# A change to a kernel

A Trainium2 kernel in raw Bass. Each change is traced through the code before it is run; then its result is given, and at the end why.

## The inputs

From the reference program:

~~~python
kernel_name = 'mk_prb_d2_jaxref_r8_6572c2'
~~~

The reference program's inputs, by name, type and shape:

~~~text
L0_attn_u: float32 [2, 1024, 256]
L0_attn_a: float32 [256]
L0_attn_b: float32 [256]
L0_attn_c: float32 [256]
L0_attn_d: float32 [256]
L0_attn_gate_w: float32 [256, 256]
L0_attn_gate_b: float32 [256]
L0_attn_d_lr_u: float32 [256, 4]
L0_attn_d_lr_v: float32 [4, 256]
L0_ffn_W_syn: float32 [1024, 256]
L0_ffn_b_syn: float32 [1024]
L0_ffn_W_out: float32 [256, 1024]
L0_ffn_b_out: float32 [256]
L0_ffn_gamma: float32 [256]
L0_ffn_beta: float32 [256]
L1_attn_Wq: float32 [2048, 256]
L1_attn_Wk: float32 [2048, 256]
L1_attn_Wv: float32 [2048, 256]
L1_attn_Wg: float32 [2048, 256]
L1_attn_Wo: float32 [256, 2048]
L1_attn_Ws1: float32 [16, 256]
L1_attn_Ws2: float32 [1024, 16]
L1_attn_bs2: float32 [1024]
L1_attn_g_norm_weight: float32 [128]
L1_ffn_lut: float32 [16]
L1_ffn_gate_idx: int32 [688, 256]
L1_ffn_up_idx: int32 [688, 256]
L1_ffn_down_idx: int32 [256, 688]
~~~

## The kernel

This version passes the check below. Parts that the changes do not touch are left out, as marked.

~~~python
from contextlib import ExitStack
import numpy as np
import concourse.bass as bass
from concourse import mybir
F32 = mybir.dt.float32
BF16 = mybir.dt.bfloat16
F16 = mybir.dt.float16
I32 = mybir.dt.int32
ALU = mybir.AluOpType
ACT = mybir.ActivationFunctionType
AX = mybir.AxisListType
P = 128
# ... lines 13 to 17 left out
HEADS, DK, M = 16, 128, 64
GH = 4
GROUPS = HEADS // GH
HD = HEADS * DK
NSYN = 1024
KN = NSYN // P
TOPK = max(1, int(NSYN * (1.0 - 0.9)))
ROUNDS = (TOPK + 7) // 8
INTER = 688
KI = (INTER + P - 1) // P
LAST = INTER - (KI - 1) * P
LUT = 16
LN_EPS = 1e-5
CLAMP = 32.0
QK_SCALE = float(DK) ** -0.5
LOW = -3.0e38
LUT_AT = (0, KD * INTER, 2 * KD * INTER)
LUT_END = LUT_AT[2] + KI * D
# ... lines 36 to 47 stand in the diff
X_SCALE = 512.0
W_TOP = 2.0 ** 14
BLOCKS = 8
W_FIRST = ((2, 6), (1, 5), (0, 4), (3, 7))
VZ = GZ = 7
def reached(eng, sem, tile, per_tile, nth):
    value = tile * per_tile + nth
    if isinstance(value, int) and value <= 0:
        return
    eng.wait_ge(sem, value)
def unit(eng, sem, tile, group, nth=1, per_unit=1):
    reached(eng, sem, tile, GROUPS * per_unit, group * per_unit + nth)
def slot(head):
    return 2 * (1 - head % 2) + head // 2
def o_slot(head):
    return 2 * (head % 2) + head // 2
def build(nc, a, out):
    with ExitStack() as ctx:
        def sb(name, shape, dt=F32):
            return ctx.enter_context(nc.sbuf_tensor(name, shape, dt))
        def sem(name):
            return ctx.enter_context(nc.semaphore(name))
        bank = ctx.enter_context(nc.psum_tensor("bank", [P, 8, 512], F32))
# ... lines 71 to 74 left out
        ws2 = sb("ws2", [17, HEADS * M])
# ... lines 76 to 86 left out
        ident = sb("ident", [P, P])
# ... lines 88 to 94 left out
        s_qk = sb("s_qk", [P, HEADS * M])
        s_v = sb("s_v", [P, HEADS // 2, DK])
        csum = sb("csum", [P, HEADS * M])
# ... lines 98 to 128 left out
        qkT = cut(1024)
        v_sb = cut(1024).rearrange("p (b n) -> p b n", b=2)
        es = cut(512).rearrange("p (b n) -> p b n", b=2)
        esT = cut(512).rearrange("p (b n) -> p b n", b=2)
        enz = cut(256)
        am = cut(512)
        wm = cut(512)
        ox = cut(256)
        pr = cut(256)
        pT = cut(256)
        osq = cut(512)
        o_sb = cut(512)
        ogT = cut(512)
        sg = cut(1024).rearrange("p (b n) -> p b n", b=2)
        small = sb("small", [P, 6, GH])
# ... lines 144 to 177 left out
        diag = [x.bitcast(BF16).rearrange("p (k n) -> p k n", k=LUT)
                for x in (s_qk[:, :], s_v[:, :, :].rearrange("p h n -> p (h n)"), csum[:, :])]
# ... lines 180 to 185 left out
        ld_misc = sem("ld_misc")
        ld_gate = sem("ld_gate")
        ld_syn = sem("ld_syn")
        ld_w = [sem(f"ld_w{n}") for n in range(BLOCKS)]
        ld_o = sem("ld_o")
        ld_lut = sem("ld_lut")
        st_xy = sem("st_xy")
        v_stat = sem("v_stat")
        g_rstd = sem("g_rstd")
        v_xn = sem("v_xn")
        t_xn = sem("t_xn")
        c_xn = sem("c_xn")
        t_gate = sem("t_gate")
        c_gate = sem("c_gate")
        v_ug = sem("v_ug")
# ... lines 201 to 206 stand in the diff
        z_hi = sem("z_hi")
        c_rope = sem("c_rope")
        g_lo = sem("g_lo")
        v_lo = sem("v_lo")
        c_hi = sem("c_hi")
        v_scale = sem("v_scale")
        t_max = sem("t_max")
        c_sq = sem("c_sq")
        g_diag = sem("g_diag")
        c_wo = sem("c_wo")
        ld_ident = sem("ld_ident")
        v_idx = sem("v_idx")
        v_deff = sem("v_deff")
        t_y = sem("t_y")
# ... lines 221 to 238 left out
        z_sb = sem("z_sb")
# ... lines 240 to 264 left out
        v_sg = sem("v_sg")
        p_qkT = sem("p_qkT")
        c_qkT = sem("c_qkT")
        p_cs = sem("p_cs")
        c_cs = sem("c_cs")
        v_enz = sem("v_enz")
        p_esT = sem("p_esT")
        c_esT = sem("c_esT")
        p_a = sem("p_a")
        v_a = sem("v_a")
        p_ok = sem("p_ok")
        p_su = sem("p_su")
        v_su = sem("v_su")
        v_soft = sem("v_soft")
        c_soft = sem("c_soft")
        p_pT = sem("p_pT")
        c_pT = sem("c_pT")
        p_w2 = sem("p_w2")
# ... lines 283 to 291 stand in the diff
        p_s2 = sem("p_s2")
        v_s2 = sem("v_s2")
        p_wo = sem("p_wo")
        v_fin = sem("v_fin")
        p_gate = sem("p_gate")
        p_up = sem("p_up")
        c_fth = sem("c_fth")
        v_f = sem("v_f")
        st_out = sem("st_out")
        block = ctx.enter_context(nc.Block())
        def apart(eng):
            eng.sem_inc(spare, 1)
        def tiles(eng, step):
            for g in range(GROUPS):
# ... lines 306 to 322 left out
        def _(sp):
# ... lines 324 to 326 left out
            sp.dma_start(ident[:], a["ident"]).then_inc(ld_ident, 16)
# ... lines 328 to 381 left out
            def step(i, g):
                now, nxt, prv, prv2, tile1, tile2 = parts(i, g)
                if g == 0 and tile2:
# ... lines 385 to 390 left out
                if g == 2 and tile2:
# ... lines 392 to 400 left out
        def _(pe):
            def mm(o, lhsT, rhs, start, stop):
                return pe.matmul(o, lhsT, rhs, start=start, stop=stop)
            def l0_xnT(j):
                reached(pe, z_xn, j, 1, 1)
                for k in range(KD):
                    ins = pe.transpose(bank[:, 5, k * P:(k + 1) * P], xn[:, k * P:(k + 1) * P], ident[:])
                ins.then_inc(z_t, 1)
            def l0_z(j):
                reached(pe, z_part, j, 5, 5)
                for c in range(2):
# ... lines 412 to 414 left out
                    for s in range(3):
                        for k in range(KD):
                            ins = mm(bank[:, Z_BANKS[c], :], x_part[:, s, k * P:(k + 1) * P], t_syn[:, k, c * 512:(c + 1) * 512], n == 0, n == 5)
                            n += 1
                    ins.then_inc(z_mm, 1)
            def l0_hT(j):
                reached(pe, z_hid, j, 1, 1)
                for n in range(KN):
                    ins = pe.transpose(bank[:, 5 + n // 4, (n % 4) * P:(n % 4 + 1) * P], zw[:, n * P:(n + 1) * P], ident[:])
                ins.then_inc(z_hT, 1)
            def l0_out(j):
                reached(pe, z_hc, j, 1, 1)
                for n in range(KN):
                    ins = mm(bank[:, 3, 0:D], hT[:, n, :], t_out[:, n, :], n == 0, n == KN - 1)
                ins.then_inc(z_out, 1)
            def l0_xT(j):
                reached(pe, z_v, j, VZ, VZ)
                for k in range(KD):
                    ins = pe.transpose(bank[:, 3, k * P:(k + 1) * P], norm[:, k * P:(k + 1) * P], ident[:])
                ins.then_inc(z_x2t, 1)
            pe.wait_ge(ld_ident, 32)
            for n in range(8):
                k, q = n // 4, n % 4
                for t in range(4):
                    pe.wait_ge(v_xn, 4 * q + t + 1)
                    ins = pe.transpose(bank[:, n, t * P:(t + 1) * P], xn_all[:, 4 * q + t, k * P:(k + 1) * P], ident[:])
# ... lines 441 to 444 left out
            mm(bank[:, 7, 0:2], ones_m, scales[:, 0:2], True, True).then_inc(t_tern, 1)
            pe.wait_ge(ld_gate, 64)
            for n in range(8):
# ... lines 448 to 450 left out
                for k in range(KD):
                    ins = mm(bank[:, n, :], gate_wT[:, k, e * P:(e + 1) * P], xnT_all[:, k, c * 512:(c + 1) * 512], k == 0, k == KD - 1)
                ins.then_inc(t_gate, 1)
            def table(*steps):
                for m in steps:
# ... lines 456 to 464 left out
                    for s in range(3):
                        for c in range(3):
                            lo, hi = c * 512, min(w, (c + 1) * 512)
                            ins = mm(bank[:, first + c, 0:hi - lo], diag[s][:, k, :], hot[:, k % 2, lo:hi],
                                     k == 0 and s == 0, k == LUT - 1 and s == 2)
                    ins.then_inc(t_hot, 1)
            def y_back(*pairs):
                for n in pairs:
                    if n > 1:
                        pe.wait_ge(v_xy, n - 1)
                    for t in range(2):
                        tile = 2 * n + t
                        for k in range(KD):
                            pe.wait_ge(v_scan, Y_STEPS * (2 * (tile // SEQ_TILES) + k + 1))
                            ins = pe.transpose(bank[:, 6 + n % 2, t * D + k * P:t * D + (k + 1) * P], ys[:, k, tile * P:(tile + 1) * P], ident[:])
# ... lines 480 to 483 left out
            for k in range(KD):
                ins = mm(bank[0:4, 3, 0:NB], lr_u[:, k, :], u_sum[:, k, :], k == 0, k == KD - 1)
            ins.then_inc(t_lr, 1)
            pe.wait_ge(c_lr, 1)
            for k in range(KD):
                ins = mm(bank[:, 4, k * NB:(k + 1) * NB], lr_v[:, k * P:(k + 1) * P], r42, True, True)
# ... lines 490 to 494 left out
            reached(pe, z_sb, 0, 2, 2)
# ... lines 496 to 505 left out
            mm(bank[:, 4, 0:BLOCKS], ones_m, w_sq, True, True).then_inc(t_max, 1)
# ... lines 507 to 520 left out
            def project(o, m, g):
                n = 0
                for xs, ws in ((0, 0), (0, 1), (1, 0)):
                    for k in range(KD):
                        b = KD * m + k
                        ins = mm(o, x_f16[:, xs, k * P:(k + 1) * P], w_f16[:, b // 4 * 4 + (b + 1) % 4, ws, g * 512:(g + 1) * 512], n == 0, n == 5)
                        n += 1
                return ins
            def step(i, g):
                now, nxt, prv, prv2, tile1, tile2 = parts(i, g)
                n1, p1, p2 = (g + 1) % GROUPS, (g - 1) % GROUPS, (g - 2) % GROUPS
                if now:
                    unit(pe, g_rope, i, g, 2, 2)
                    for h in range(2 * GH):
                        ins = pe.transpose(bank[:, h // GH, (h % GH) * P:(h % GH + 1) * P], qk[:, h * P:(h + 1) * P], ident[:])
                    ins.then_inc(p_qkT, 1)
                    unit(pe, c_es, i, g)
                    if g == 0:
                        reached(pe, reset_qk, i, 2, 2)
                    if g == 2 and tile1:
                        reached(pe, z_v, i + 1, VZ, 1)
                    mm(bank[:, 3, 0:256], tri[:], es[:, g % 2, :], True, False)
                    mm(bank[:, 3, 0:256], last_row[:], csum[:, g * 256:(g + 1) * 256], False, True).then_inc(p_cs, 1)
                if prv:
                    unit(pe, v_soft, i, g - 1, N_SOFT, N_SOFT)
                    unit(pe, v_s2, i, g - 2)
                    if g == 1 and tile2:
                        reached(pe, z_c, i + 2, 1, 1)
# ... lines 549 to 565 stand in the diff
                    reached(pe, v_f, i, V_F, 0)
                    for c in range(KI):
                        r = P if c < KI - 1 else LAST
                        ins = mm(bank[:, 2, 0:D], f_th[0:r, c, :], w_down[0:r, c, :], False, False)
                    ins.then_inc(p_down, 1)
                if g == 0 and now:
                    ffn(w_gate, 0, p_gate)
                if g == 3 and now:
                    ffn(w_up, 0, p_up)
                if now:
                    unit(pe, v_sg, i, g)
# ... lines 577 to 584 stand in the diff
                    if p2 == 0:
                        reached(pe, v_fin, i, 1, 0)
                    for h in range(GH):
# ... lines 588 to 600 stand in the diff
                    for k in range(KD):
                        ins = mm(bank[0:16, 3, 0:P], ws1[:, k, :], xT[:, k, :], k == 0, k == KD - 1)
                    ins.then_inc(p_s1, 1)
                if nxt:
                    if g == 0:
                        reached(pe, v_f, i, V_F, V_F // 2)
                    if g == 3:
                        reached(pe, v_f, i, V_F, V_F)
                    project(bank[:, 0, :], 0, n1)
                    project(bank[:, 1, :], 1, n1).then_inc(p_qk, 1)
                if now:
                    unit(pe, v_a, i, g)
                    unit(pe, v_su, i, g - GROUPS)
                    for h in range(GH):
                        s = (GH * g + h) * M
# ... lines 616 to 621 stand in the diff
                    ins.then_inc(p_su, 1)
                if prv:
                    unit(pe, v_w2, i, g - 1)
                    unit(pe, v_s2, i, g - 1 - GROUPS)
                    if g == 1:
                        reached(pe, reset_v, i, 1, 1)
                    if now:
                        unit(pe, c_v, i, g)
                    else:
                        unit(pe, c_v, i, g - 1)
                    for h in range(GH):
                        lo, q, w = (h % 2) * M, h // 2, slot(h) * P
                        o = bank[:, 6 + h % 2, q * P:(q + 1) * P]
                        mm(o, wm[:, w:w + P], v_sb[:, p1 % 2, h * P:(h + 1) * P], True, False)
                        ins = mm(o, pT[lo:lo + M, q * P:(q + 1) * P], s_v[lo:lo + M, 2 * p1 + q, :], False, True)
                    ins.then_inc(p_o, 1)
                if nxt:
                    if g == 3:
                        reached(pe, c_s1, i + 1, 1, 1)
# ... lines 641 to 647 stand in the diff
                        unit(pe, v_su, i, g)
                    for h in range(GH):
                        lo, q = (h % 2) * M, h // 2
                        ins = mm(bank[lo:lo + M, 5, q * P:(q + 1) * P], es[:, p1 % 2, h * M:(h + 1) * M], v_sb[:, p1 % 2, h * P:(h + 1) * P], True, True)
                    ins.then_inc(p_s2, 1)
                if nxt:
                    if now:
# ... lines 655 to 661 stand in the diff
                if g == 0 and tile2:
                    if prv:
                        unit(pe, v_s2, i, g - 1)
                    else:
                        unit(pe, v_su, i, g)
# ... lines 667 to 673 stand in the diff
                        unit(pe, c_v, i, g + 1)
                        l0_z(i + 2)
                    if tile1:
                        unit(pe, v_sc, i, g + 1)
                        l0_out(i + 1)
            def ffn(w, first, done):
                for c in range(KI):
                    r = P if c < KI - 1 else LAST
                    for k in range(KD):
                        ins = mm(bank[0:r, first + c // 3, (c % 3) * P:(c % 3 + 1) * P], w[:, k, c * P:c * P + r], xT[:, k, :], k == 0, k == KD - 1)
                ins.then_inc(done, 1)
            step(0, -1)
            tiles(pe, step)
        @block.scalar
        def _(act):
            def copy(o, i_, scale=1.0):
                return act.activation(o, i_, ACT.Copy, scale=scale)
            for n in range(8):
                act.wait_ge(t_xn, n + 1)
                copy(xnT_all[:, n // 4, (n % 4) * 512:(n % 4 + 1) * 512], bank[:, n, :]).then_inc(c_xn, 1)
            act.wait_ge(ld_gate, 64)
            act.activation(aa, cols[:, 0, :], ACT.Tanh).then_inc(c_aa, 1)
            for n in range(8):
                e = n // 4
                act.wait_ge(t_gate, n + 1)
                act.activation(ug[:, e, (n % 4) * 512:(n % 4 + 1) * 512], bank[:, n, :], ACT.Sigmoid,
                               bias=cols[:, 4, e:e + 1]).then_inc(c_gate, 1)
            act.wait_ge(t_lr, 1)
            copy(r42, bank[0:4, 3, 0:NB]).then_inc(c_lr, 1)
            def l0_xnT(j):
                reached(act, z_t, j, 1, 1)
                reached(act, z_part, j, 5, 0)
                copy(xnT[:], bank[:, 5, 0:D]).then_inc(z_c, 1)
            def l0_hT(j):
                reached(act, z_hT, j, 1, 1)
                copy(hT, bank[:, 5:7, :]).then_inc(z_hc, 1)
            def l0_xT(j):
                reached(act, z_x2t, j, 1, 1)
                reached(act, p_up, j, 1, 0)
                copy(xT[:], bank[:, 3, 0:D]).then_inc(z_x2, 1)
                unit(act, p_g, j, 0, 0)
                unit(act, p_v, j, 0, 0)
                copy(x_f16[:, 0, :], bank[:, 3, 0:D], X_SCALE).then_inc(z_hi, 1)
            def table(n):
                at, w = LUT_PARTS[n]
                act.wait_ge(t_hot, LUT * (n + 1))
                for c in range(3):
                    lo, hi = c * 512, min(w, (c + 1) * 512)
                    copy(w_lut[:, at + lo:at + hi], bank[:, (0 if n % 2 == 0 else 3) + c, 0:hi - lo], 0.5 if n == 2 else 1.0).then_inc(c_lut, 1)
            def squares(done, *blocks):
                for n, b in enumerate(blocks, done):
# ... lines 725 to 728 left out
                    act.activation(arena[:, 1024:3072], src, ACT.Square, accum_out=w_sq[:, b:b + 1]).then_inc(c_sq, 1)
# ... lines 730 to 736 left out
            def w_high(n):
                for b in W_FIRST[n]:
# ... lines 739 to 741 left out
                    if b < 4:
                        act.activation(w_f16[:, (b + 1) % 4, 0, :], src, ACT.Copy, scale=w_scale).then_inc(c_hi, 1)
                    else:
                        act.activation(src, src, ACT.Copy, scale=w_scale).then_inc(c_scaled, 1)
                        act.wait_ge(c_scaled, n + 1)
                        copy(w_f16[:, 4 + (b + 1) % 4, 0, :], src).then_inc(c_hi, 1)
            act.wait_ge(v_scale, 8)
            w_high(0)
            w_high(1)
            act.activation(rope_tab[:], rope_tab[:], ACT.Copy, scale=unscale).then_inc(c_rope, 1)
            l0_hT(0)
            w_high(2)
            act.wait_ge(ld_o, 16)
            wo_flat = wo[:, :, :].rearrange("p h n -> p (h n)")
            act.activation(wo_flat, wo_flat, ACT.Copy, scale=half_norm).then_inc(c_wo, 1)
            w_high(3)
            table(2)
            l0_xT(0)
            def step(i, g):
                now, nxt, prv, prv2, tile1, tile2 = parts(i, g)
                p1 = (g - 1) % GROUPS
                if now:
# ... lines 764 to 784 stand in the diff
                    for r, b, lo, w, k0 in F_PARTS:
                        act.activation(f_th[0:r, k0:k0 + w // P, :].rearrange("p k t -> p (k t)"), bank[0:r, b, lo:lo + w],
                                       ACT.Tanh, scale=0.5).then_inc(c_fth, 1)
                if g == 3 and tile1:
                    l0_xT(i + 1)
                if (g == 3 and tile1) or g == -1:
# ... lines 791 to 805 stand in the diff
                    unit(act, p_v, i, g + 1)
                    unit(act, p_s2, i, g - 1)
                    act.activation(v_sb[:, (g + 1) % 2, :], bank[:, 7, :], ACT.Copy, scale=unscale).then_inc(c_v, 1)
                if g == 1 and tile1:
# ... lines 810 to 816 stand in the diff
            step(0, -1)
            tiles(act, step)
        @block.vector
        def _(dve):
            tt, ts, stt = dve.tensor_tensor, dve.tensor_scalar, dve.scalar_tensor_tensor
            def l0_xn(j):
                reached(dve, l_x, j, 16, 16)
                reached(dve, z_t, j, 1, 0)
                reached(dve, z_xnb, j, 1, 0)
                ts(xn[:], x_in[:], mean1[:, bass.ds(j, 1), 0:1].rearrange("p a b -> p (a b)"), rstd1[:, bass.ds(j, 1)], ALU.subtract, ALU.mult).then_inc(z_xn, 1)
            def l0_zsb(j):
                reached(dve, z_hid, j, 1, 0)
                for c in range(2):
                    reached(dve, z_mm, j, 2, c + 1)
                    stt(z[:, c * 512:(c + 1) * 512], bank[:, Z_BANKS[c], :], scales[:, 2:3], b_syn[:, c * 512:(c + 1) * 512], ALU.mult, ALU.add).then_inc(z_sb, 1)
            def l0_top(j, steps):
                for n in steps:
                    r, strike = n // 2, n % 2
                    if n == 0:
                        reached(dve, z_sb, j, 2, 2)
                    else:
                        reached(dve, z_top, j, N_TOP, n)
# ... lines 839 to 847 left out
            def l0_hidden(j):
                reached(dve, z_top, j, N_TOP, N_TOP - 1)
                k = TOPK - 8 * (ROUNDS - 1) - 1
                ts(thr[:], top8[:, (ROUNDS - 1) % 2, k:k + 1], 0.0, None, ALU.max).then_inc(z_top, 1)
                reached(dve, z_top, j, N_TOP, N_TOP)
                stt(zw, z, thr[:, 0:1], z, ALU.is_ge, ALU.mult).then_inc(z_hid, 1)
            def l0_norm(j, part):
                par = j % 2
                if part == 0:
# ... lines 857 to 859 left out
                    stt(norm[:], bank[:, 3, 0:D], scales[:, 3:4], xn_b[:], ALU.mult, ALU.add).then_inc(z_v, 1)
# ... lines 861 to 865 left out
                elif part == 1:
                    reached(dve, z_g, j, GZ, 2)
                    ts(norm[:], norm[:], mv[:, 0, 0:1], rs[:, 0, 1:2], ALU.subtract, ALU.mult).then_inc(z_v, 1)
# ... lines 869 to 876 left out
                else:
                    reached(dve, z_g, j, GZ, 7)
                    x = x1[:, bass.ds(par, 1), :].rearrange("p a d -> p (a d)")
                    ts(norm[:], x, mv[:, 1, 0:1], rs[:, 1, 1:2], ALU.subtract, ALU.mult).then_inc(z_v, 1)
# ... lines 881 to 891 left out
            dve.tensor_copy(ident_b[:], ident[:]).then_inc(v_const, 1)
            dve.tensor_copy(lut_b[:, 0, :], lut[:, 0, :]).then_inc(v_lut, 1)
            for s in (1, 2):
                dve.wait_ge(v_lut, 2 * s - 1)
                tt(lut[:, s, :], lut[:, s - 1, :], lut_b[:, s - 1, :], ALU.subtract).then_inc(v_lut, 1)
# ... lines 897 to 899 left out
            for t in range(TILES):
                ts(xn_all[:, t, :], x_all[:, t, :], mean1[:, t, 0:1], rstd1[:, t:t + 1], ALU.subtract, ALU.mult).then_inc(v_xn, 1)
# ... lines 902 to 904 left out
            dve.tensor_reduce(scales[:, 0:1], syn_flat, AX.X, ALU.add, apply_absolute_value=True).then_inc(v_tern, 1)
            dve.tensor_reduce(scales[:, 1:2], out_flat, AX.X, ALU.add, apply_absolute_value=True).then_inc(v_tern, 1)
            dve.wait_ge(t_tern, 1)
            ts(scales[:, 2:4], bank[:, 7, 0:2], 1.0 / (NSYN * D), None, ALU.mult).then_inc(v_tern, 1)
            dve.wait_ge(v_tern, 3)
            ts(scales[:, 4:6], scales[:, 2:4], 1e-8, 0.5, ALU.add, ALU.mult).then_inc(v_tern, 1)
            dve.wait_ge(v_tern, 4)
            ts(scales[:, 6:8], scales[:, 4:6], -1.0, None, ALU.mult).then_inc(v_tern, 1)
# ... lines 913 to 915 left out
            stt(t_syn[:, :, :].rearrange("p k n -> p (k n)"), syn_flat, scales[:, 4:5], tern_tmp, ALU.is_gt, ALU.subtract).then_inc(v_tern, 1)
# ... lines 917 to 919 left out
            stt(out_flat, out_flat, scales[:, 5:6], tern_tmp, ALU.is_gt, ALU.subtract).then_inc(v_tern, 1)
# ... lines 921 to 934 left out
            for n in range(4):
# ... lines 936 to 938 left out
                tt(r, r, xnT_all[:, e, s * T:(s + 1) * T], ALU.mult).then_inc(v_ug, 1)
# ... lines 940 to 942 left out
            dve.tensor_reduce(u_sum, ug.rearrange("p k (s t) -> p k s t", s=NB), AX.X, ALU.add).then_inc(v_ug, 1)
# ... lines 944 to 947 left out
            dve.reciprocal(col_t[:, 1, :], col_t[:, 0, :]).then_inc(v_ug, 1)
            dve.wait_ge(v_ug, 7)
            tt(col_t[:, 2, :], aa, col_t[:, 1, :], ALU.mult).then_inc(v_ug, 1)
            tt(col_t[:, 3, :], cols[:, 1, :], cols[:, 2, :], ALU.mult).then_inc(v_ug, 1)
# ... lines 952 to 955 left out
            for s in range(NB):
                for e in range(KD):
# ... lines 958 to 961 left out
                    ts(b_r, u_r, col_t[:, 3, e:e + 1], None, ALU.mult).then_inc(v_scan, 1)
                    dve.wait_ge(v_scan, n + 1)
                    ts(b_r[:, 0:1], b_r[:, 0:1], col_t[:, 2, e:e + 1], None, ALU.mult).then_inc(v_scan, 1)
                    one_hot(m)
                    dve.wait_ge(v_scan, n + 2)
                    dve.tensor_tensor_scan(y_r, aa[:, e:e + 1].to_broadcast([P, T]), b_r, 0.0, ALU.mult, ALU.add).then_inc(v_scan, 1)
                    one_hot(m + 1)
                    if n == 0:
                        dve.wait_ge(t_lr, 2)
                        stt(d_eff, bank[:, 4, 0:KD * NB].rearrange("p (k s) -> p k s", k=KD), 1.0 / (T * 4.0),
                            cols[:, 3, :, None].to_broadcast([P, KD, NB]), ALU.mult, ALU.add).then_inc(v_deff, 1)
                        dve.wait_ge(v_deff, 1)
                    dve.wait_ge(v_scan, n + 3)
                    stt(y_r, u_r, d_eff[:, e, s:s + 1], y_r, ALU.mult, ALU.add).then_inc(v_scan, 1)
# ... lines 976 to 980 left out
                    if s == 1:
                        for q in range(4 * e, 4 * e + 4):
                            dve.wait_ge(t_y, q + 1)
                            r = x_all[:, 2 * q:2 * q + 2, :].rearrange("p t d -> p (t d)")
                            tt(r, r, bank[:, 6 + q % 2, :], ALU.add).then_inc(v_xy, 1)
            dve.tensor_copy(idx_b[2], idx_i[:, LUT_AT[2]:LUT_END]).then_inc(v_idx, 1)
            def w_low(n):
# ... lines 988 to 990 left out
                hi, lo = (w_f16[:, (b + 1) % 4, q, :] for q in range(2))
                stt(lo, src, w_scale, hi, ALU.mult, ALU.subtract).then_inc(v_lo, 1)
            def x_low(j):
                reached(dve, z_hi, j, 1, 1)
                stt(x_f16[:, 1, :], bank[:, 3, 0:D], X_SCALE, x_f16[:, 0, :], ALU.mult, ALU.subtract).then_inc(z_lo, 1)
            for n in range(N_TOP - 1):
# ... lines 997 to 1000 left out
                if n == LUT + 7:
                    dve.wait_ge(t_max, 1)
                    dve.tensor_reduce(w_sum, bank[:, 4, 0:BLOCKS], AX.X, ALU.add).then_inc(v_scale, 1)
# ... lines 1004 to 1008 left out
                    dve.reciprocal(w_inv, w_pow).then_inc(v_scale, 1)
                    ts(w_scale, w_pow, W_TOP, None, ALU.mult).then_inc(v_scale, 1)
                    dve.wait_ge(v_scale, 4)
                    ts(unscale, w_inv, 1.0 / (W_TOP * X_SCALE), None, ALU.mult).then_inc(v_scale, 1)
                    dve.wait_ge(v_scale, 6)
                    ts(half_unscale, unscale, 0.5, None, ALU.mult).then_inc(v_scale, 1)
                    dve.wait_ge(v_scale, 7)
                    tt(half_norm, gnorm[:, 0:1], half_unscale, ALU.mult).then_inc(v_scale, 1)
            one_hot(*range(LUT + N_TOP - 1, LUT + TOP0_AT))
# ... lines 1018 to 1029 left out
            x_low(0)
            l0_top(1, range(6, TOP_FIRST))
            def renew(i, states, done):
# ... lines 1033 to 1035 left out
                if isinstance(i, int):
                    if i % SEQ_TILES == 0:
                        zero()
                    else:
                        dve.sem_inc(done, len(states))
                else:
# ... lines 1042 to 1044 left out
                    with dve.Else():
                        dve.sem_inc(done, len(states))
            def rope(i, g):
# ... lines 1048 to 1050 left out
                cos = rope_now[:, None, None, 0:64].to_broadcast([P, 2 * GH, 2, 64])
                sin = rope_now[:, None, None, 64:128].to_broadcast([P, 2 * GH, 2, 64])
                tt(t1.rearrange("p (h a m) -> p h a m", a=2, m=64), v, cos, ALU.mult).then_inc(v_rope, 1)
                tt(t2.rearrange("p (h a m) -> p h a m", a=2, m=64), v[:, :, ::-1, :], sin, ALU.mult).then_inc(v_rope, 1)
            def heads(x, n):
                return x.rearrange("p (h m) -> p h m", h=GH)
            def over(x, n):
                return x[:, :, None].to_broadcast([P, GH, n])
            def step(i, g):
                now, nxt, prv, prv2, tile1, tile2 = parts(i, g)
                p1 = (g - 1) % GROUPS
                j, top = None, []
                if (g in (2, 3) and tile2) or (g in (0, 1) and tile1):
                    j, top = i + (2 if g in (2, 3) else 1), list(range(*TOP_OF[g]))
                def some(n):
                    l0_top(j, top[:n])
                    del top[:n]
                if g == -1:
                    j, top = 1, list(range(TOP_FIRST, TOP_OF[3][1]))
                if g == 2 and tile1:
                    l0_norm(i + 1, 0)
                if g == 2 and tile2:
# ... lines 1073 to 1082 stand in the diff
                        f = f_th[0:r, k0:k0 + w // P, :].rearrange("p k t -> p (k t)")
                        stt(f, f, 1.0, bank[0:r, b, lo:lo + w], ALU.add, ALU.mult).then_inc(v_f, 1)
                if g == 3 and now:
                    for n, (r, b, lo, w, k0) in enumerate(F_PARTS):
                        reached(dve, p_up, i, 1, 1)
                        reached(dve, v_f, i, V_F, 3)
                        f = f_th[0:r, k0:k0 + w // P, :].rearrange("p k t -> p (k t)")
                        tt(f, f, bank[0:r, b, lo:lo + w], ALU.mult).then_inc(v_f, 1)
                if now:
# ... lines 1092 to 1109 stand in the diff
                    if g in (3, -1):
                        reached(dve, rope_ld, i + 1 if g == 3 else i, 1, 1)
                    rope(i, g + 1)
                if now:
                    unit(dve, p_su, i, g)
                    s = s_qk[:, g * 256:(g + 1) * 256]
# ... lines 1116 to 1126 stand in the diff
                    renew(i + 1, [s_qk[:], csum[:]], reset_qk)
                if g == 2 and tile1:
                    l0_norm(i + 1, 1)
                if prv:
                    unit(dve, p_s2, i, g - 1)
                    s = s_v[:, 2 * p1:2 * p1 + 2, :]
                    tt(s, s, bank[:, 5, 0:256].rearrange("p (q n) -> p q n", q=2), ALU.add).then_inc(v_s2, 1)
                if nxt:
                    unit(dve, p_s, i, g + 1)
# ... lines 1136 to 1174 stand in the diff
                if g == 2 and tile1:
                    l0_norm(i + 1, 3)
                if g == -1:
                    dve.wait_ge(t_hot, 3 * LUT)
                    renew(0, [s_qk[:], csum[:]], reset_qk)
                some(len(top))
            step(0, -1)
            tiles(dve, step)
        @block.gpsimd
        def _(pool):
            tt, ts = pool.tensor_tensor, pool.tensor_scalar
            pool.wait_ge(v_stat, 2 * TILES)
            pool.wait_ge(v_const, 1)
            ts(rstd1[:], mean1[:, :, 1], LN_EPS, None, ALU.add).then_inc(g_rstd, 1)
            pool.wait_ge(g_rstd, 1)
            tt(rstd1[:], rstd1[:], half_neg[:], ALU.pow).then_inc(g_rstd, 1)
            def l0_parts(j):
                reached(pool, z_c, j, 1, 1)
                reached(pool, z_mm, j, 2, 0)
                for n in range(5):
# ... lines 1195 to 1199 left out
                    else:
                        ins = tt(xnT[:], xnT[:], x_part[:, n // 2, :], ALU.subtract)
                    ins.then_inc(z_part, 1)
            def l0_xnb(j):
                reached(pool, z_xn, j, 1, 1)
                reached(pool, z_v, j, VZ, 1 - VZ)
                tt(xn_b[:], xn[:], rows[:, 0, :], ALU.add).then_inc(z_xnb, 1)
            def l0_norm(j, part):
                par = j % 2
                n = 0 if part == 0 else 5
                if part != 1:
# ... lines 1211 to 1213 left out
                    ts(rs[:, q, 0:1], mv[:, q, 1:2], LN_EPS, None, ALU.add).then_inc(z_g, 1)
                    reached(pool, z_g, j, GZ, n + 1)
                    tt(rs[:, q, 1:2], rs[:, q, 0:1], half_neg[:, 0:1], ALU.pow).then_inc(z_g, 1)
                else:
                    reached(pool, z_v, j, VZ, 4)
                    tt(norm[:], norm[:], rows[:, 1, :], ALU.mult).then_inc(z_g, 1)
                    reached(pool, z_g, j, GZ, 3)
                    tt(norm[:], norm[:], rows[:, 2, :], ALU.add).then_inc(z_g, 1)
# ... lines 1222 to 1225 left out
                    tt(x, norm[:], xy_in[:], ALU.add).then_inc(z_g, 1)
            pool.wait_ge(v_lut, 5)
            pool.wait_ge(v_const, 4)
            for s in range(3):
                tt(diag[s], ident_b[:, None, :].to_broadcast([P, LUT, P]), lut_b[:, s, :, None].to_broadcast([P, LUT, P]), ALU.mult).then_inc(g_diag, 1)
# ... lines 1231 to 1235 left out
            tt(w_root, w_sum, half_neg[:, 0:1], ALU.pow).then_inc(g_root, 1)
            for n in range(4):
# ... lines 1238 to 1240 left out
                hi, lo = (w_f16[:, 4 + (b + 1) % 4, q, :] for q in range(2))
                tt(lo, src, hi, ALU.subtract).then_inc(g_lo, 1)
# ... lines 1243 to 1249 left out
            def step(i, g):
                now, nxt, prv, prv2, tile1, tile2 = parts(i, g)
                if g == -1:
                    rope_rows(0)
                if g == 3 and tile1:
                    unit(pool, v_rope, i, g, 2, 2)
                    apart(pool)
                    rope_rows(i + 1)
                if g == 1 and tile2:
                    l0_parts(i + 2)
                if g == 2 and tile1:
                    l0_norm(i + 1, 0)
                if nxt:
                    unit(pool, v_rope, i, g + 1, 2, 2)
                    unit(pool, p_su, i, g)
                    tt(half(qk, 0), half(t1, 0), half(t2, 0), ALU.subtract).then_inc(g_rope, 1)
# ... lines 1266 to 1273 stand in the diff
                    unit(pool, g_r, i, g - 1, 1, 2)
                    tt(small[:, 5, :], small[:, 3, :], half_neg[:, 0:GH], ALU.pow).then_inc(g_r, 1)
                if g == 2 and tile1:
                    l0_norm(i + 1, 2)
                if g == 2 and tile2:
                    l0_xnb(i + 2)
            step(0, -1)
            tiles(pool, step)
_OUT = (TILES * P, D)
def kernel(**inputs):
    import numpy as _np
    import concourse.bacc as _bacc
    from concourse import mybir as _mybir
    from concourse.bass_utils import run_bass_kernel_spmd as _run
# ... lines 1288 to 1292 left out
    inv = _np.float32(1.0) / _np.float32(10000.0) ** (_np.arange(0, DK, 2, dtype=_np.float32) / _np.float32(DK))
# ... lines 1294 to 1297 left out
    arrays = {
        "u": arr("L0_attn_u").reshape(TILES * P, D),
        "ident": _np.eye(P, dtype=_np.float32),
# ... lines 1301 to 1304 left out
        "gnorm": arr("L1_attn_g_norm_weight").reshape(DK, 1),
# ... lines 1306 to 1322 left out
        "bs2": arr("L1_attn_bs2").reshape(1, HEADS * M),
# ... lines 1324 to 1334 left out
~~~

## The check

Each version is built for the chip and then run in the instruction-level simulator with its race detector on. The run must end, and the outputs must be finite and agree with the reference within bounds. A version can fail by a data race, a semaphore race, a deadlock, NaN or inf, wrong values, a read of memory that it has not written, or a refusal by the build. The simulator fills memory that was never written with NaN and refuses most reads of bytes that still belong to an earlier tile.

## Change 1, to the kernel above

~~~diff
--- before.py
+++ after.py
@@ -36,12 +36,12 @@
 ARENA = 12544
 MISC = 11
 Y_STEPS = 4
-N_SOFT = 7
+N_SOFT = 4
 N_TOP = 2 * ROUNDS
 LUT_PARTS = ((0, KD * INTER), (KD * INTER, KD * INTER), (2 * KD * INTER, KI * D))
 F_PARTS = ((P, 0, 0, 3 * P, 0), (P, 1, 0, 2 * P, 3), (LAST, 1, 2 * P, P, KI - 1))
 V_F = 2 * len(F_PARTS)
-TOP_OF = {2: (0, 6), 3: (6, 14), 0: (14, 21), 1: (21, N_TOP - 1)}
+TOP_OF = {2: (0, 6), 3: (6, 14), 0: (14, 22), 1: (22, N_TOP - 1)}
 TOP_FIRST = 8
 TOP0_AT = 27
 Z_BANKS = (7, 6)
@@ -201,6 +201,8 @@
         t_lr = sem("t_lr")
         c_lr = sem("c_lr")
         v_scan = sem("v_scan")
+        g_pr = sem("g_pr")
+        g_osg = sem("g_osg")
         c_scaled = sem("c_scaled")
         g_root = sem("g_root")
         z_lo = sem("z_lo")
@@ -283,9 +285,7 @@
         v_w2 = sem("v_w2")
         p_o = sem("p_o")
         c_o = sem("c_o")
-        v_oss = sem("v_oss")
         g_r = sem("g_r")
-        v_og4 = sem("v_og4")
         v_og = sem("v_og")
         p_ogT = sem("p_ogT")
         c_ogT = sem("c_ogT")
@@ -549,17 +549,9 @@
                     for h in range(2):
                         ins = pe.transpose(bank[:, 5, h * P:(h + 1) * P], pr[:, h * P:(h + 1) * P], ident[:])
                     ins.then_inc(p_pT, 1)
-                if prv2:
-                    unit(pe, v_og, i, g - 2)
-                    if g == 2 and tile2:
-                        reached(pe, z_sb, i + 2, 2, 2)
-                    for h in range(GH):
-                        ins = pe.transpose(bank[:, 6, h * P:(h + 1) * P], o_sb[:, o_slot(h) * P:(o_slot(h) + 1) * P], ident[:])
-                    ins.then_inc(p_ogT, 1)
                 if now:
-                    unit(pe, c_cs, i, g)
                     for h in range(2):
-                        ins = pe.transpose(bank[:, 3, h * P:(h + 1) * P], es[:, g % 2, h * P:(h + 1) * P], ident[:])
+                        ins = pe.transpose(bank[:, 5, (2 + h) * P:(3 + h) * P], es[:, g % 2, h * P:(h + 1) * P], ident[:])
                     ins.then_inc(p_esT, 1)
                     unit(pe, c_qkT, i, g, 2, 2)
                 if g == 0 and has_before(i):
@@ -577,8 +569,25 @@
                     for h in range(GH):
                         ins = mm(bank[:, 4, h * P:(h + 1) * P], qkT[:, 512 + h * P:512 + (h + 1) * P], qkT[:, h * P:(h + 1) * P], True, True)
                     ins.then_inc(p_a, 1)
+                if prv2:
+                    unit(pe, v_og, i, g - 2)
+                    if now:
+                        unit(pe, c_cs, i, g)
+                    for h in range(GH):
+                        ins = pe.transpose(bank[:, 3, h * P:(h + 1) * P], o_sb[:, o_slot(h) * P:(o_slot(h) + 1) * P], ident[:])
+                    ins.then_inc(p_ogT, 1)
+                if prv:
+                    unit(pe, c_pT, i, g - 1)
+                    if now:
+                        unit(pe, c_esT, i, g)
+                    if g == 2 and tile2:
+                        reached(pe, z_sb, i + 2, 2, 2)
+                    for h in range(GH):
+                        lo, q = (h % 2) * M, h // 2
+                        ins = mm(bank[:, 6 - h % 2, q * P:(q + 1) * P], esT[lo:lo + M, p1 % 2, q * P:(q + 1) * P], pT[lo:lo + M, q * P:(q + 1) * P], True, True)
+                    ins.then_inc(p_w2, 1)
                 if g == 3 and tile1:
-                    unit(pe, c_esT, i, g)
+                    unit(pe, c_ogT, i, g - 2)
                     l0_xT(i + 1)
                 if prv2:
                     unit(pe, c_ogT, i, g - 2)
@@ -588,13 +597,6 @@
                         ins = mm(bank[:, 2, 0:D], ogT[:, h * P:(h + 1) * P], wo[:, GH * p2 + h, :],
                                  p2 == 0 and h == 0, p2 == GROUPS - 1 and h == GH - 1)
                     ins.then_inc(p_wo, 1)
-                if prv:
-                    unit(pe, c_pT, i, g - 1)
-                    unit(pe, c_ogT, i, g - 2)
-                    for h in range(GH):
-                        lo, q = (h % 2) * M, h // 2
-                        ins = mm(bank[:, 6 - h % 2, q * P:(q + 1) * P], esT[lo:lo + M, p1 % 2, q * P:(q + 1) * P], pT[lo:lo + M, q * P:(q + 1) * P], True, True)
-                    ins.then_inc(p_w2, 1)
                 if (g == 3 and tile1) or g == -1:
                     reached(pe, z_x2, i + 1 if g == 3 else i, 1, 1)
                     reached(pe, z_lo, i + 1 if g == 3 else i, 1, 1)
@@ -616,6 +618,7 @@
                         mm(bank[:, 4, h * M:(h + 1) * M], am[:, h * P:(h + 1) * P], es[:, g % 2, h * M:(h + 1) * M], True, False)
                         ins = mm(bank[:, 4, h * M:(h + 1) * M], qkT[:, h * P:(h + 1) * P], s_qk[:, s:s + M], False, True)
                     ins.then_inc(p_ok, 1)
+                    unit(pe, c_esT, i, g)
                     unit(pe, v_w2, i, g - 1)
                     for h in range(GH):
                         ins = mm(bank[:, 5, h * M:(h + 1) * M], qk[:, 512 + h * P:512 + (h + 1) * P], es[:, g % 2, h * M:(h + 1) * M], True, True)
@@ -641,7 +644,8 @@
                     elif g == -1:
                         reached(pe, c_s1, i, 1, 1)
                     else:
-                        unit(pe, c_esT, i, g)
+                        unit(pe, c_cs, i, g)
+                        unit(pe, c_ogT, i, g - 2)
                     mm(bank[:, 3, 0:256], s16[:], ws2[:, n1 * 256:(n1 + 1) * 256], True, True).then_inc(p_s, 1)
                 if prv:
                     if now:
@@ -655,7 +659,7 @@
                         unit(pe, v_soft, i, g, 1, N_SOFT)
                     project(bank[:, 4, :], 3, n1).then_inc(p_g, 1)
                     if prv:
-                        unit(pe, c_o, i, g - 1, 2, 2)
+                        unit(pe, c_o, i, g - 1, 1, 5)
                     if g == -1:
                         reached(pe, z_sb, 1, 2, 2)
                     project(bank[:, 7, :], 2, n1).then_inc(p_v, 1)
@@ -667,7 +671,7 @@
                     l0_xnT(i + 2)
                 if g == 1:
                     if tile1:
-                        unit(pe, c_o, i, g - 1, 2, 2)
+                        unit(pe, c_o, i, g - 1, 1, 5)
                         unit(pe, v_s2, i, g - 1)
                         l0_hT(i + 1)
                     if tile2:
@@ -764,21 +768,23 @@
                     unit(act, p_qkT, i, g)
                     unit(act, p_ok, i, g - 1)
                     copy(qkT[:, 0:512], bank[:, 0, :]).then_inc(c_qkT, 1)
+                    copy(qkT[:, 512:1024], bank[:, 1, :]).then_inc(c_qkT, 1)
                     unit(act, p_cs, i, g)
                     copy(csum[:, g * 256:(g + 1) * 256], bank[:, 3, 0:256]).then_inc(c_cs, 1)
-                    copy(qkT[:, 512:1024], bank[:, 1, :]).then_inc(c_qkT, 1)
                 if prv:
                     unit(act, p_pT, i, g - 1)
                     unit(act, p_o, i, g - 2)
+                    if now:
+                        unit(act, p_esT, i, g)
                     copy(pT, bank[:, 5, 0:256]).then_inc(c_pT, 1)
+                if now:
+                    unit(act, p_esT, i, g)
+                    unit(act, p_w2, i, g - 2)
+                    copy(esT[:, g % 2, :], bank[:, 5, 256:512]).then_inc(c_esT, 1)
                 if prv2:
                     unit(act, p_ogT, i, g - 2)
                     unit(act, p_wo, i, g - 3)
-                    copy(ogT, bank[:, 6, :]).then_inc(c_ogT, 1)
-                if now:
-                    unit(act, p_esT, i, g)
-                    unit(act, p_w2, i, g - 2)
-                    copy(esT[:, g % 2, :], bank[:, 3, 0:256]).then_inc(c_esT, 1)
+                    copy(ogT, bank[:, 3, :]).then_inc(c_ogT, 1)
                 if g == 0 and now:
                     reached(act, p_gate, i, 1, 1)
                     reached(act, p_down, i, 1, 0)
@@ -791,15 +797,22 @@
                     reached(act, p_s1, i + 1 if g == 3 else i, 1, 1)
                     unit(act, p_s, i, g)
                     copy(s16[0:16, :], bank[0:16, 3, 0:P]).then_inc(c_s1, 1)
-                if now:
-                    unit(act, v_soft, i, g, 3, N_SOFT)
-                    act.activation(ox, ox, ACT.Exp).then_inc(c_soft, 1)
                 if prv:
                     unit(act, p_o, i, g - 1)
-                    unit(act, v_oss, i, g - 2)
                     unit(act, p_ogT, i, g - 2)
-                    act.activation(osq, bank[:, 6:8, 0:256], ACT.Square).then_inc(c_o, 1)
+                    unit(act, g_r, i, g - 2, 1, 2)
+                    unit(act, c_o, i, g - 2, 5, 5)
                     copy(o_sb, bank[:, 6:8, 0:256]).then_inc(c_o, 1)
+                if now:
+                    unit(act, v_soft, i, g, 2, N_SOFT)
+                    for h in range(GH):
+                        x = ox[:, h * M:(h + 1) * M]
+                        act.activation(x, x, ACT.Exp, bias=small[:, 0, h:h + 1], scale=-1.0, accum_out=small[:, 1, h:h + 1]).then_inc(c_soft, 1)
+                if prv:
+                    unit(act, c_o, i, g - 1, 1, 5)
+                    for w in range(GH):
+                        act.activation(osq[:, w * P:(w + 1) * P], o_sb[:, w * P:(w + 1) * P], ACT.Square,
+                                       accum_out=small[:, 4, w:w + 1]).then_inc(c_o, 1)
                 if nxt:
                     unit(act, v_sc, i, g + 1)
                     act.activation(es[:, (g + 1) % 2, :], es[:, (g + 1) % 2, :], ACT.Exp).then_inc(c_es, 1)
@@ -810,7 +823,7 @@
                     l0_hT(i + 1)
                 if nxt:
                     unit(act, p_g, i, g + 1)
-                    unit(act, v_og, i, g - 1)
+                    unit(act, g_osg, i, g - 1)
                     act.activation(sg[:, (g + 1) % 2, :], bank[:, 4, :], ACT.Tanh, scale=half_unscale).then_inc(c_th, 1)
                 if g == 0 and tile2:
                     l0_xnT(i + 2)
@@ -1073,10 +1086,6 @@
                     l0_zsb(i + 2)
                 if g == 0 and tile2:
                     l0_xn(i + 2)
-                if now:
-                    unit(dve, c_cs, i, g)
-                    unit(dve, v_soft, i, g - 1, N_SOFT, N_SOFT)
-                    dve.reciprocal(enz, csum[:, g * 256:(g + 1) * 256]).then_inc(v_enz, 1)
                 if g == 0 and now:
                     for n, (r, b, lo, w, k0) in enumerate(F_PARTS):
                         reached(dve, c_fth, i, 3, 3)
@@ -1092,18 +1101,22 @@
                     unit(dve, p_a, i, g)
                     unit(dve, p_ok, i, g - 1)
                     tt(heads(am, P), heads(bank[:, 4, :], P), tri[:, None, :].to_broadcast([P, GH, P]), ALU.mult).then_inc(v_a, 1)
-                if g == 3 and tile1:
-                    x_low(i + 1)
                 if prv:
                     unit(dve, p_w2, i, g - 1)
                     unit(dve, p_o, i, g - 2)
                     tt(wm.rearrange("p (b q t) -> p b q t", b=2, q=2), bank[:, 5:7, 0:256].rearrange("p b (q t) -> p b q t", q=2),
                        tri[:, None, None, :].to_broadcast([P, 2, 2, P]), ALU.mult).then_inc(v_w2, 1)
+                if g == 3 and tile1:
+                    x_low(i + 1)
                 if g == 1 and has_before(i):
                     reached(dve, p_wo, i, GROUPS, 0)
                     reached(dve, st_out, i - 1, 16, 0)
                     x = x1[:, bass.ds((i + 1) % 2, 1), :].rearrange("p a d -> p (a d)")
                     tt(o_fin[:], x, bank[:, 2, 0:D], ALU.add).then_inc(v_fin, 1)
+                if now:
+                    unit(dve, c_cs, i, g)
+                    unit(dve, v_soft, i, g - 1, N_SOFT, N_SOFT)
+                    dve.reciprocal(enz, csum[:, g * 256:(g + 1) * 256]).then_inc(v_enz, 1)
                 if g >= 0:
                     some(2)
                 if nxt:
@@ -1116,11 +1129,9 @@
                     tt(s, s, bank[:, 5, 0:256], ALU.add).then_inc(v_su, 1)
                     unit(dve, p_ok, i, g)
                     unit(dve, v_enz, i, g)
-                    stt(ox, bank[:, 4, 0:256], QK_SCALE, enz, ALU.mult, ALU.mult).then_inc(v_soft, 1)
+                    stt(ox, bank[:, 4, 0:256], -QK_SCALE, enz, ALU.mult, ALU.mult).then_inc(v_soft, 1)
                     unit(dve, v_soft, i, g, 1, N_SOFT)
-                    dve.tensor_reduce(small[:, 0, :], heads(ox, M), AX.X, ALU.max).then_inc(v_soft, 1)
-                    unit(dve, v_soft, i, g, 2, N_SOFT)
-                    tt(heads(ox, M), heads(ox, M), over(small[:, 0, :], M), ALU.subtract).then_inc(v_soft, 1)
+                    dve.tensor_reduce(small[:, 0, :], heads(ox, M), AX.X, ALU.min).then_inc(v_soft, 1)
                 if g == 3 and tile1:
                     reached(dve, p_ok, i, GROUPS, GROUPS)
                     reached(dve, c_cs, i, GROUPS, GROUPS)
@@ -1136,39 +1147,27 @@
                     unit(dve, c_es, i, g)
                     unit(dve, p_s2, i, g - 1)
                     ts(es[:, (g + 1) % 2, :], bank[:, 3, 0:256], -CLAMP, CLAMP, ALU.max, ALU.min).then_inc(v_sc, 1)
+                some(1)
                 if g == 1 and tile1:
-                    some(2)
+                    some(len(top))
                     l0_hidden(i + 1)
-                if prv:
-                    unit(dve, c_o, i, g - 1, 1, 2)
-                    dve.tensor_reduce(small[:, 4, :], heads(osq, DK), AX.X, ALU.add).then_inc(v_oss, 1)
                 if now:
-                    unit(dve, c_soft, i, g)
-                    dve.tensor_reduce(small[:, 1, :], heads(ox, M), AX.X, ALU.add).then_inc(v_soft, 1)
-                    unit(dve, v_soft, i, g, 4, N_SOFT)
+                    unit(dve, c_soft, i, g, GH, GH)
                     dve.reciprocal(small[:, 2, :], small[:, 1, :]).then_inc(v_soft, 1)
-                    tt(ox, ox, enz, ALU.mult).then_inc(v_soft, 1)
-                    unit(dve, v_soft, i, g, 6, N_SOFT)
-                    unit(dve, p_pT, i, g - 1)
-                    tt(heads(pr, M), heads(ox, M), over(small[:, 2, :], M), ALU.mult).then_inc(v_soft, 1)
+                    unit(dve, v_soft, i, g, 3, N_SOFT)
+                    unit(dve, g_pr, i, g)
+                    tt(heads(pr, M), heads(pr, M), over(small[:, 2, :], M), ALU.mult).then_inc(v_soft, 1)
                 if g == 2 and tile1:
                     l0_norm(i + 1, 2)
-                if prv:
-                    unit(dve, g_r, i, g - 1, 2, 2)
-                    unit(dve, v_sg, i, g - 1)
-                    unit(dve, c_o, i, g - 1, 2, 2)
-                    for h in range(GH):
-                        w = o_slot(h)
-                        o = o_sb[:, w * P:(w + 1) * P]
-                        ins = stt(o, o, small[:, 5, w:w + 1], sg[:, p1 % 2, h * P:(h + 1) * P], ALU.mult, ALU.mult)
-                        ins.then_inc(v_og4, 1)
-                    unit(dve, v_og4, i, g - 1, 4, 4)
-                    dve.sem_inc(v_og, 1)
                 some(1)
                 if nxt:
                     unit(dve, c_th, i, g + 1)
                     r = sg[:, (g + 1) % 2, :]
                     stt(r, r, 1.0, bank[:, 4, :], ALU.add, ALU.mult).then_inc(v_sg, 1)
+                if prv:
+                    unit(dve, g_r, i, g - 1, 2, 2)
+                    unit(dve, g_osg, i, g - 1)
+                    tt(heads(o_sb, P), heads(o_sb, P), over(small[:, 5, :], P), ALU.mult).then_inc(v_og, 1)
                 if g == 0 and now:
                     reached(dve, v_s2, i, GROUPS, 0)
                     renew(i, [s_v[:]], reset_v)
@@ -1266,8 +1265,15 @@
                     tt(half(qk, 1), half(t1, 1), half(t2, 1), ALU.add).then_inc(g_rope, 1)
                 if g == 2 and tile1:
                     l0_norm(i + 1, 1)
+                if now:
+                    unit(pool, c_soft, i, g, GH, GH)
+                    unit(pool, p_pT, i, g - 1)
+                    tt(pr, ox, enz, ALU.mult).then_inc(g_pr, 1)
                 if prv:
-                    unit(pool, v_oss, i, g - 1)
+                    unit(pool, c_o, i, g - 1, 5, 5)
+                    unit(pool, v_sg, i, g - 1)
+                    o = o_sb.rearrange("p (b q n) -> p b q n", b=2, q=2)
+                    tt(o, o, sg[:, (g - 1) % 2, :].rearrange("p (q b n) -> p b q n", b=2, q=2), ALU.mult).then_inc(g_osg, 1)
                     unit(pool, v_og, i, g - 2)
                     apart(pool)
                     ts(small[:, 3, :], small[:, 4, :], 1.0 / DK, LN_EPS, ALU.mult, ALU.add).then_inc(g_r, 1)
~~~

### Trace

1. Hunks in order.
- Constants: `N_SOFT` 7→4; `TOP_OF` splits at 22.
- Semaphores: `g_pr`, `g_osg` added; `v_oss`, `v_og4` removed.
- PE: `es` transposes move to bank 5, columns 256:512; `o_sb` transposes to bank 3, after `p_a`; `p_w2` (banks 6, 5) moves earlier; waits before `l0_xT`, `p_su`, `p_s` change; `c_o` counts 5 per unit.
- ACT: second `qkT` copy earlier; `esT` from bank 5, `ogT` from bank 3; `o_sb` copy, four Exp and four Square with `accum_out`; Tanh waits `g_osg`.
- DVE: `enz` reciprocal and `x_low` later; negated scale with min; `some()` calls change; one `o_sb` multiply.
- Pool: new `tt(pr, ox, enz)` and `o_sb` times `sg`.

2. Counts. `v_soft` per unit: stt 1, min 2, reciprocal 3, `pr` multiply 4, equal to `N_SOFT`. `c_soft` rises 4, waited `GH, GH` by DVE and Pool. `c_o`: copy 1, squares 2..5. For i=0, g=1, Pool waits 5; for i=1, g=0 it waits 20-5+5=20, the end of unit 3. One engine raises each, and the Trainium skill, "PSUM — Partial Sum Buffer", gives the ScalarE and VectorE queues as strict FIFO and ties an engine-attached increment to completion. Each value names one instruction.

3. Top-k. `TOPK`=102, `ROUNDS`=13, `N_TOP`=26. g=0 runs steps 14..21. g=1 holds 22..24: `some(2)`, `some(1)`, then `some(len(top))` with nothing left. `l0_hidden` waits `z_top` 25, which those 25 steps supply. With `j=None` the list is empty and nothing is emitted.

4. Bank 5. Can PE write columns 256:512 while ACT copies `pT` from 0:256? The same skill page counts disjoint columns of one bank as a collision. The added `if now: unit(act, p_esT, i, g)` before the `pT` copy closes it. Earlier readers: `v_s2(g-2)` is waited directly, `v_su(g-1)` precedes `v_soft(g-1)`=4, `z_c` is waited at g=1, and `l0_out` waits `z_hc` before step 2 begins. At i=0, g=0 the `prv` waits are absent; step -1 waited `z_sb` for tile 1, downstream of `z_c`, and `c_es` follows `table(2)` and `l0_hT(0)` on ACT. `p_w2` then waits `c_pT(g-1)` and `c_esT(g)`; `p_su` waits `c_esT(g)` and `v_w2(g-1)`.

5. Bank 6. `p_w2` lost its `c_ogT` wait, but `ogT` no longer passes through this bank. Once the steps are full, at any g but 2, the last reader is the `o_sb` copy of unit g-2; `v_og(g-2)`, waited just above, depends on `g_osg`, which depends on `c_o`=5. At g=2 DVE's `l0_zsb` read is covered by the moved `reached(pe, z_sb, i + 2, 2, 2)`. Banks 6 and 7 now have one ACT reader, so `c_o, 1, 5` suffices before `p_v` and `l0_hT`.

6. Bank 3. Sequence per step: `p_cs`, `c_cs`, `o_sb` transposes (wait `c_cs(g)`), `c_ogT`, then `p_s` (waits `c_cs(g)`, `c_ogT(g-2)`; at g=3 `c_s1` instead). At i=0, g=0 the second value is -1 and is skipped, with no transposes issued. At g=3 `l0_xT` waits `c_ogT(1)`, downstream of `c_cs(3)`; `p_s1` waits `z_x2` and `z_lo`. In trailing steps without `now`, PE waited `c_ogT(g-3)` for `p_wo` one step earlier. The `p_cs` pair opens with start=True and nothing writes between its two matmuls.

7. Softmax buffers. `ox` holds -y; the bias is min(-y) = -max(y); Exp of -1·(-y) - max(y) matches the old value. `pr` = `ox`·`enz`·`small[:, 2]`, the old product.
- Next DVE write of `ox` and `small[:, 0]`: DVE waited `c_soft` and `g_pr` in the previous step.
- `enz`: `unit(dve, v_soft, i, g - 1, N_SOFT, N_SOFT)` follows the `g_pr` wait.
- `small[:, 1]`: written by Exp before its first read; the rewrite waits `v_soft(g)`=2, above the earlier reciprocal.
- `pr`: Pool waits `p_pT(g-1)`; DVE waits `g_pr`; PE waits `v_soft`=4.
- `csum`: the later reciprocal is waited through `v_enz` before `renew` at g=3.

8. Output buffers. The `o_sb` copy waits `p_ogT(g-2)` and `c_o`=5 of g-2, the latter also covering `osq`. Squares wait `c_o`=1; `small[:, 4]` is protected by `g_r(g-2)`=1. Pool overwrites `o_sb` only after `c_o`=5; DVE after `g_osg` and `g_r`=2. `small[:, 3]` and `small[:, 5]` are rewritten after `v_og(g-2)`. Layout: slot (b, q) = `o_slot(h)` with b=h%2, q=h//2; `sg` as `(q b n)` gives h=2q+b, so heads 0,1,2,3 meet slots 0,2,1,3. `small[:, 4:6]` stays in slot order. Tanh into `sg[(g+1)%2]` waits `g_osg(g-1)`, the reader of that parity, which itself waited `v_sg(g-1)`.

9. `qkT[:, 512:1024]` is read by `p_a(g-1)`, issued before `p_ok(g-1)`; matmuls complete in program order by the PSUM page, and `p_ok(g-1)` is waited. `esT[g%2]` keeps `p_w2(g-2)`.

10. Legality. Pool's new operands `pr`, `ox`, `enz`, `o_sb`, `sg` are SBUF fp32 with three free dims at most. The Trainium skill, "ScalarE activation tables: per-element evaluation and per-set limits", allows a per-partition SBUF bias together with the accumulator output. It describes that output as added into the engine's accumulator; whether the builder clears it per call is not printed, though `squares` uses that form for separate sums. Semaphore count and allocations are unchanged.

11. Is there a cycle?
- g=0: DVE waits `c_fth`, which ACT now issues after `c_ogT`, needing `p_ogT`, behind `p_a`. `p_a` waits `v_sg(g)` and `p_ogT` waits `v_og(g-2)`, both from DVE's previous step.
- ACT waits `p_o(g-1)` before Exp; `p_o` needs `v_w2(g-1)`, early in DVE's step, and nothing from `c_soft(g)`.
- DVE's `v_s2` and `v_sc` waits need `p_s`, gated by `c_ogT` or `c_s1`, both ahead of Exp.
- Pool's `g_pr` sits behind `g_rope` (`p_su(g)`, `v_rope(g+1)`), both produced before DVE waits `g_pr`. At g=2 it sits behind `l0_norm` part 1, waiting `z_v` 4. Lines 861-865, 869-876 and 1222-1225 are left out; the printed part-1 `ts` precedes DVE's `g_pr` wait.
- g=3: `p_w2`, `l0_xT`, `z_hi`, `x_low`, `p_s1` form a chain consistent with DVE's new order.
- Tanh waits `g_osg`, needing `c_o`=5, issued earlier on ACT.

12. No printed line leaves an unordered access, a wrong count or a cycle. The riskiest new access is the `es` transpose sharing bank 5 with `pT`, closed by `unit(act, p_esT, i, g)` before the `pT` copy and `unit(pe, c_esT, i, g)` before later writes. Residual doubt lies in the left-out prologue and `parts`. The version is expected to pass.

Verdict before the run: it passes the check (chance of passing: 82 in 100).

### Result

The version passed the check.

## Why change 1 passed

A near version failed with a data race:

~~~text
PsumBankConflict: PSUM bank conflict (core 0): Activation READ(bank) and the earlier PE WRITE(bank) both use PSUM bank 5, partitions 0-31, and nothing orders them: the earlier instruction is PE instruction #672 and engine Activation is only synchronized with PE instructions through #670.
Prior Instruction I-1002 :  PE Matmult out=[dt.float32@bank_set+2944:[[4096, 128], [1, 128]]] in=[dt.float32@ident_set:[[128, 128], [1, 128]], dt.float32@arena_set+6528:[[12544, 128], [1, 128]]] start_tensor_calc=True stop_tensor_calc=True is_transpose=True tile_size=(128, 128) tile_position=(0, 0)  update:S[p_esT]++1
[cut]
~~~

From that version to this one:

~~~diff
--- before.py
+++ after.py
@@ -775,4 +775,6 @@
                     unit(act, p_pT, i, g - 1)
                     unit(act, p_o, i, g - 2)
+                    if now:
+                        unit(act, p_esT, i, g)
                     copy(pT, bank[:, 5, 0:256]).then_inc(c_pT, 1)
                 if now:
@@ -796,4 +798,10 @@
                     unit(act, p_s, i, g)
                     copy(s16[0:16, :], bank[0:16, 3, 0:P]).then_inc(c_s1, 1)
+                if prv:
+                    unit(act, p_o, i, g - 1)
+                    unit(act, p_ogT, i, g - 2)
+                    unit(act, g_r, i, g - 2, 1, 2)
+                    unit(act, c_o, i, g - 2, 5, 5)
+                    copy(o_sb, bank[:, 6:8, 0:256]).then_inc(c_o, 1)
                 if now:
                     unit(act, v_soft, i, g, 2, N_SOFT)
@@ -802,9 +810,4 @@
                         act.activation(x, x, ACT.Exp, bias=small[:, 0, h:h + 1], scale=-1.0, accum_out=small[:, 1, h:h + 1]).then_inc(c_soft, 1)
                 if prv:
-                    unit(act, p_o, i, g - 1)
-                    unit(act, p_ogT, i, g - 2)
-                    unit(act, g_r, i, g - 2, 1, 2)
-                    unit(act, c_o, i, g - 2, 5, 5)
-                    copy(o_sb, bank[:, 6:8, 0:256]).then_inc(c_o, 1)
                     unit(act, c_o, i, g - 1, 1, 5)
                     for w in range(GH):
~~~

The riskiest edit puts the `es` transposes in `bank[:, 5, (2 + h) * P:(3 + h) * P]`, columns 256:512, in the bank from which ACT copies `pT` at columns 0:256. PE issues them right after `p_pT` with no wait between, so `unit(act, p_pT, i, g - 1)` alone lets ACT read bank 5 while PE still writes it. The Trainium skill, "PSUM — Partial Sum Buffer", states the rule: two engines on one bank and quadrant collide even at disjoint columns, so the guard goes by bank, not by address. The message agrees.

The line that keeps it right is `if now: unit(act, p_esT, i, g)` before `copy(pT, bank[:, 5, 0:256])`. The near version lacks it. Its message names I-1002, a PE transpose that updates `p_esT`, at offset 2944 = 5·512 + 384, the h=1 transpose. ACT is synchronized through #670 while the write is #672, which fits two transposes after `p_pT`. The ACT reader is cut from the message, but in the near version the `pT` copy is the only ACT read of bank 5 in the step that comes before a wait on `p_esT`. The other difference between the two versions moves the `o_sb` copy, which reads banks 6 and 7, not bank 5. The kernel before the change sent these transposes to bank 3 behind `c_cs`. Later PE writes to bank 5 wait on `c_esT`. By that page the near version risks wrong reads on a chip (not run); the simulator pass settles nothing about the chip.

The trace in hindsight. The forecast was right. Step 4 decided it, naming the bank 5 collision and the added `p_esT` wait; the near version's failure confirms that the wait is needed. Step 5's "one ACT reader" holds only for the `p_o` output: ACT also reads bank 7 for `v_sb` and bank 6 for `hT`. Recounts agree: `v_soft` 4, `c_o` 5 per unit (5 at i=0, g=1; 20 at i=1, g=0), `N_TOP` 26, slots 0,2,1,3. Step 4's i=0, g=0 case and step 11's g=2 case leaned partly on left-out lines (prologue, `parts`, the `l0_norm` waits). Step 10's doubt on whether `accum_out` is cleared per call is settled for the simulator only, by the matching outputs, as are the cycle doubts.

To carry over. When a change moves a PE output into unused columns of a PSUM bank that another engine reads, check that every reader of that bank is ordered against the new write, as by a wait on its semaphore or on a later PE instruction's, and that later PE writes are ordered after the new reader. Disjoint columns give no protection.
